# Edge pass of the GNN kernel: scaled leaky-ReLU operand moved to ScalarE through PSUM, deeper MOVED buffer, one-hot reloads on the ACT queue, shifted group pipeline

A Trainium2 kernel in raw Bass, reviewed for correctness before it was run.

## The reference

~~~python
import numpy as np
import jax
import jax.numpy as jnp
def _softmax(x, axis=-1):
    return jax.nn.softmax(x, axis=axis)
def _gelu(x):
    return jax.nn.gelu(x, approximate=True)
def _silu(x):
    return jax.nn.silu(x)
def _sigmoid(x):
    return jax.nn.sigmoid(x)
def _layernorm(x, axis=-1, eps=1e-05):
    m = jnp.mean(x, axis=axis, keepdims=True)
    v = jnp.var(x, axis=axis, keepdims=True)
    return (x - m) / jnp.sqrt(v + eps)
def _scatter_add(tgt, idx, src, axis=0):
    return tgt.at[idx].add(src)
def _segment_sum(src, seg, n):
    return jax.ops.segment_sum(src, seg, n)
kernel_name = 'mk_gnn_preln_d4_gnn_r8_c6eebd'
def setup_inputs(seed: int=0):
    np.random.seed(seed)
    _w = jnp.asarray
    def _rec_inputs():
        import jax
        import jax.numpy as jnp
        _gk = jax.random.key(seed)
        x = -0.000202 + 1 * jax.random.normal(jax.random.fold_in(_gk, 1), (12500, 64), jnp.float32)
        src = jax.random.randint(jax.random.fold_in(_gk, 2), (200000,), 0, 12500, jnp.int32)
        dst = jnp.minimum((12500 * jax.random.uniform(jax.random.fold_in(_gk, 3), (200000,)) ** 2.0).astype(jnp.int32), 99999)
        _o = jnp.argsort(dst, stable=True)
        src = src[_o]
        dst = dst[_o]
        edge_type_4 = jax.random.randint(jax.random.fold_in(_gk, 13), (200000,), 0, 4, jnp.int32)
        edge_weight = jax.random.uniform(jax.random.fold_in(_gk, 14), (200000,), jnp.float32, 0.0, 0.999999)
        return (x, src, dst, edge_type_4, edge_weight)
    x, src, dst, edge_type_4, edge_weight = _rec_inputs()
    def _L0_gnn_setup():
        import jax, jax.numpy as jnp
        import numpy as np
        N_NODES = 12500
        N_EDGES = 200000
        DIM = 64
        key = jax.random.key(seed)
        ks = jax.random.split(key, 5)
        x = jax.random.normal(ks[0], (N_NODES, DIM), dtype=jnp.float32)
        edge_index = jax.random.randint(ks[1], (2, N_EDGES), 0, N_NODES, dtype=jnp.int64)
        scale = 1.0 / np.sqrt(DIM)
        W1 = jax.random.normal(ks[2], (DIM, DIM), dtype=jnp.float32) * scale
        b1 = jnp.zeros((DIM,), dtype=jnp.float32)
        W2 = jax.random.normal(ks[3], (DIM, DIM), dtype=jnp.float32) * scale
        b2 = jnp.zeros((DIM,), dtype=jnp.float32)
        return {'x': x, 'edge_index': edge_index, 'W1': W1, 'b1': b1, 'W2': W2, 'b2': b2}
    _L0_gnn_all = _L0_gnn_setup()
    _L0_gnn_in = {k: v for k, v in _L0_gnn_all.items() if k in ('W1', 'b1', 'W2', 'b2')}
    del _L0_gnn_all
    def _L1_gnn_setup():
        import jax, jax.numpy as jnp
        import numpy as np
        N = 6250
        E = 100000
        H = 64
        K = 4
        STEPS = 4
        def _gru_cell(a, feat, w_ih, w_hh, b_ih, b_hh):
            gi = a @ w_ih.T + b_ih
            gh = feat @ w_hh.T + b_hh
            i_r, i_z, i_n = jnp.split(gi, 3, axis=-1)
            h_r, h_z, h_n = jnp.split(gh, 3, axis=-1)
            r = jax.nn.sigmoid(i_r + h_r)
            z = jax.nn.sigmoid(i_z + h_z)
            n = jnp.tanh(i_n + r * h_n)
            return (1.0 - z) * n + z * feat
        key = jax.random.key(seed)
        ks = jax.random.split(key, 10)
        s = 0.05
        return {'h': jax.random.normal(ks[0], (N, H), jnp.float32), 'W': jax.random.normal(ks[1], (K, H, H), jnp.float32) * s, 'b': jax.random.normal(ks[2], (K, H), jnp.float32) * s, 'w_ih': jax.random.normal(ks[3], (3 * H, H), jnp.float32) * s, 'w_hh': jax.random.normal(ks[4], (3 * H, H), jnp.float32) * s, 'b_ih': jax.random.normal(ks[5], (3 * H,), jnp.float32) * s, 'b_hh': jax.random.normal(ks[6], (3 * H,), jnp.float32) * s, 'src': jax.random.randint(ks[7], (E,), 0, N, dtype=jnp.int32), 'dst': jax.random.randint(ks[8], (E,), 0, N, dtype=jnp.int32), 'etypes': jax.random.randint(ks[9], (E,), 0, K, dtype=jnp.int32)}
    _L1_gnn_all = _L1_gnn_setup()
    _L1_gnn_in = {k: v for k, v in _L1_gnn_all.items() if k in ('W', 'b', 'w_ih', 'w_hh', 'b_ih', 'b_hh')}
    del _L1_gnn_all
    def _L2_gnn_setup():
        import jax, jax.numpy as jnp
        import numpy as np
        N_NODES = 12500
        N_EDGES = 156250
        DIM = 64
        def _gcn_norm(edge_index, num_nodes):
            loop = jnp.arange(num_nodes, dtype=edge_index.dtype)
            row = jnp.concatenate([edge_index[0], loop])
            col = jnp.concatenate([edge_index[1], loop])
            w = jnp.ones(row.shape[0], dtype=jnp.float32)
            deg = jax.ops.segment_sum(w, col, num_segments=num_nodes)
            dinv = jnp.where(deg > 0, jax.lax.rsqrt(deg), 0.0)
            norm = dinv[row] * dinv[col]
            return (row, col, norm)
        def _gcn_conv(h, row, col, norm, W, b, num_nodes):
            h = h @ W
            msg = h[row] * norm[:, None]
            out = jax.ops.segment_sum(msg, col, num_segments=num_nodes)
            return out + b
        key = jax.random.key(seed)
        ks = jax.random.split(key, 7)
        x = jax.random.normal(ks[0], (N_NODES, DIM), dtype=jnp.float32)
        edge_index = jax.random.randint(ks[1], (2, N_EDGES), 0, N_NODES, dtype=jnp.int64)
        edge_weight = jax.random.uniform(ks[2], (N_EDGES,), dtype=jnp.float32)
        s = 1.0 / np.sqrt(DIM)
        W1 = jax.random.uniform(ks[3], (DIM, DIM), dtype=jnp.float32, minval=-s, maxval=s)
        b1 = jnp.zeros((DIM,), dtype=jnp.float32)
        W2 = jax.random.uniform(ks[4], (DIM, DIM), dtype=jnp.float32, minval=-s, maxval=s)
        b2 = jnp.zeros((DIM,), dtype=jnp.float32)
        return {'x': x, 'edge_index': edge_index, 'edge_weight': edge_weight, 'W1': W1, 'b1': b1, 'W2': W2, 'b2': b2}
    _L2_gnn_all = _L2_gnn_setup()
    _L2_gnn_in = {k: v for k, v in _L2_gnn_all.items() if k in ('W1', 'b1', 'W2', 'b2')}
    del _L2_gnn_all
    def _L3_gnn_setup():
        import jax, jax.numpy as jnp
        import numpy as np
        NEG_SLOPE = 0.3
        BN_EPS = 1e-05
        key = jax.random.key(seed)
        k1, k2, k3, k4 = jax.random.split(key, 4)
        N, E, IN_DIM, OUT_DIM = (6250, 100000, 64, 64)
        feature = jax.random.normal(k1, (N, IN_DIM), dtype=jnp.float32)
        edge_index = jax.random.randint(k2, (2, E), 0, N, dtype=jnp.int64)
        lim = 1.0 / np.sqrt(2 * IN_DIM)
        W = jax.random.uniform(k3, (OUT_DIM, 2 * IN_DIM), minval=-lim, maxval=lim, dtype=jnp.float32)
        b = jax.random.uniform(k4, (OUT_DIM,), minval=-lim, maxval=lim, dtype=jnp.float32)
        gamma = jnp.ones((OUT_DIM,), dtype=jnp.float32)
        beta = jnp.zeros((OUT_DIM,), dtype=jnp.float32)
        return {'feature': feature, 'edge_index': edge_index, 'W': W, 'b': b, 'gamma': gamma, 'beta': beta}
    _L3_gnn_all = _L3_gnn_setup()
    _L3_gnn_in = {k: v for k, v in _L3_gnn_all.items() if k in ('W', 'b', 'gamma', 'beta')}
    del _L3_gnn_all
    return {'x': x, 'src': src, 'dst': dst, 'edge_type_4': edge_type_4, 'edge_weight': edge_weight, 'L0_gnn_W1': _L0_gnn_in['W1'], 'L0_gnn_b1': _L0_gnn_in['b1'], 'L0_gnn_W2': _L0_gnn_in['W2'], 'L0_gnn_b2': _L0_gnn_in['b2'], 'L1_gnn_W': _L1_gnn_in['W'], 'L1_gnn_b': _L1_gnn_in['b'], 'L1_gnn_w_ih': _L1_gnn_in['w_ih'], 'L1_gnn_w_hh': _L1_gnn_in['w_hh'], 'L1_gnn_b_ih': _L1_gnn_in['b_ih'], 'L1_gnn_b_hh': _L1_gnn_in['b_hh'], 'L2_gnn_W1': _L2_gnn_in['W1'], 'L2_gnn_b1': _L2_gnn_in['b1'], 'L2_gnn_W2': _L2_gnn_in['W2'], 'L2_gnn_b2': _L2_gnn_in['b2'], 'L3_gnn_W': _L3_gnn_in['W'], 'L3_gnn_b': _L3_gnn_in['b'], 'L3_gnn_gamma': _L3_gnn_in['gamma'], 'L3_gnn_beta': _L3_gnn_in['beta']}
def reference(x, src, dst, edge_type_4, edge_weight, L0_gnn_W1, L0_gnn_b1, L0_gnn_W2, L0_gnn_b2, L1_gnn_W, L1_gnn_b, L1_gnn_w_ih, L1_gnn_w_hh, L1_gnn_b_ih, L1_gnn_b_hh, L2_gnn_W1, L2_gnn_b1, L2_gnn_W2, L2_gnn_b2, L3_gnn_W, L3_gnn_b, L3_gnn_gamma, L3_gnn_beta):
    import jax
    import jax.numpy as jnp
    def _L0_gnn_ref(x, edge_index, W1, b1, W2, b2):
        import jax, jax.numpy as jnp
        import numpy as np
        N_NODES = 12500
        N_EDGES = 200000
        DIM = 64
        src, dst = (edge_index[0], edge_index[1])
        msg = jax.nn.relu(x[src])
        agg = jax.ops.segment_sum(msg, dst, num_segments=x.shape[0])
        h = (1.0 + 0.0) * x + agg
        h = jax.nn.relu(h @ W1 + b1) @ W2 + b2
        return jax.nn.relu(h)
    def _L1_gnn_ref(h, W, b, w_ih, w_hh, b_ih, b_hh, src, dst, etypes):
        import jax, jax.numpy as jnp
        import numpy as np
        N = 6250
        E = 100000
        H = 64
        K = 4
        STEPS = 4
        def _gru_cell(a, feat, w_ih, w_hh, b_ih, b_hh):
            gi = a @ w_ih.T + b_ih
            gh = feat @ w_hh.T + b_hh
            i_r, i_z, i_n = jnp.split(gi, 3, axis=-1)
            h_r, h_z, h_n = jnp.split(gh, 3, axis=-1)
            r = jax.nn.sigmoid(i_r + h_r)
            z = jax.nn.sigmoid(i_z + h_z)
            n = jnp.tanh(i_n + r * h_n)
            return (1.0 - z) * n + z * feat
        num_nodes = h.shape[0]
        def step(feat, _):
            transformed = jnp.einsum('nd,khd->knh', feat, W) + b[:, None, :]
            msgs = transformed[etypes, src]
            a = jax.ops.segment_sum(msgs, dst, num_segments=num_nodes)
            feat = _gru_cell(a, feat, w_ih, w_hh, b_ih, b_hh)
            return (feat, None)
        feat, _ = jax.lax.scan(step, h, None, length=STEPS)
        return feat
    def _L2_gnn_ref(x, edge_index, edge_weight, W1, b1, W2, b2):
        import jax, jax.numpy as jnp
        import numpy as np
        N_NODES = 12500
        N_EDGES = 156250
        DIM = 64
        def _gcn_norm(edge_index, num_nodes):
            loop = jnp.arange(num_nodes, dtype=edge_index.dtype)
            row = jnp.concatenate([edge_index[0], loop])
            col = jnp.concatenate([edge_index[1], loop])
            w = jnp.ones(row.shape[0], dtype=jnp.float32)
            deg = jax.ops.segment_sum(w, col, num_segments=num_nodes)
            dinv = jnp.where(deg > 0, jax.lax.rsqrt(deg), 0.0)
            norm = dinv[row] * dinv[col]
            return (row, col, norm)
        def _gcn_conv(h, row, col, norm, W, b, num_nodes):
            h = h @ W
            msg = h[row] * norm[:, None]
            out = jax.ops.segment_sum(msg, col, num_segments=num_nodes)
            return out + b
        n = x.shape[0]
        row, col, norm = _gcn_norm(edge_index, n)
        h = _gcn_conv(x, row, col, norm, W1, b1, n)
        h = jax.nn.relu(h)
        out = _gcn_conv(h, row, col, norm, W2, b2, n)
        return out
    def _L3_gnn_ref(feature, edge_index, W, b, gamma, beta):
        import jax, jax.numpy as jnp
        import numpy as np
        NEG_SLOPE = 0.3
        BN_EPS = 1e-05
        N = feature.shape[0]
        src, dst = (edge_index[0], edge_index[1])
        x_i = feature[dst]
        x_j = feature[src]
        msg_in = jnp.concatenate([x_i, x_j - x_i], axis=-1)
        h = msg_in @ W.T + b
        mean = jnp.mean(h, axis=0)
        var = jnp.var(h, axis=0)
        h = (h - mean) * jax.lax.rsqrt(var + BN_EPS) * gamma + beta
        h = jnp.where(h >= 0, h, NEG_SLOPE * h)
        summed = jax.ops.segment_sum(h, dst, num_segments=N)
        counts = jax.ops.segment_sum(jnp.ones((h.shape[0],), h.dtype), dst, num_segments=N)
        return summed / jnp.maximum(counts, 1.0)[:, None]
    edge_index = jnp.stack([src, dst])
    h = jnp.maximum(_layernorm(x, axis=-1), 0.0)
    x = x + _L0_gnn_ref(h, edge_index, L0_gnn_W1, L0_gnn_b1, L0_gnn_W2, L0_gnn_b2)
    h = jnp.maximum(_layernorm(x, axis=-1), 0.0)
    x = x + _L1_gnn_ref(h, L1_gnn_W, L1_gnn_b, L1_gnn_w_ih, L1_gnn_w_hh, L1_gnn_b_ih, L1_gnn_b_hh, src, dst, edge_type_4)
    h = jnp.maximum(_layernorm(x, axis=-1), 0.0)
    x = x + _L2_gnn_ref(h, edge_index, edge_weight, L2_gnn_W1, L2_gnn_b1, L2_gnn_W2, L2_gnn_b2)
    h = jnp.maximum(_layernorm(x, axis=-1), 0.0)
    x = x + _L3_gnn_ref(h, edge_index, L3_gnn_W, L3_gnn_b, L3_gnn_gamma, L3_gnn_beta)
    return x
_drawn_inputs = setup_inputs
def setup_inputs(seed=0):
    import zlib
    import numpy as np
    out = dict(_drawn_inputs(seed))
    spreads = {'L0_gnn_b1': (0.0, 0.8),
     'L0_gnn_b2': (0.0, 0.8),
     'L2_gnn_b1': (0.0, 0.8),
     'L2_gnn_b2': (0.0, 0.613),
     'L3_gnn_gamma': (1.0, 0.6),
     'L3_gnn_beta': (0.0, 0.8)}
    factors = {'L1_gnn_w_hh': 4.212,
     'L1_gnn_b_ih': 8.0,
     'L1_gnn_b_hh': 8.0,
     'L2_gnn_W1': 2.731,
     'L3_gnn_b': 64.0,
     'L1_gnn_b': 2.875}
    for name, (base, spread) in spreads.items():
        noise = np.random.default_rng([zlib.crc32(name.encode()), seed]).standard_normal(out[name].shape)
        drawn = base * np.exp(spread * noise) if base else spread * noise
        out[name] = jnp.asarray(drawn.astype(out[name].dtype))
    for name, factor in factors.items():
        out[name] = (out[name] * factor).astype(out[name].dtype)
    return out
~~~

## The kernel before

This version passed the check below.

Parts that the change does not touch are left out, as marked.

~~~python
import math
from contextlib import ExitStack
import concourse.bass as bass
from concourse import mybir
F32 = mybir.dt.float32
I32 = mybir.dt.int32
BF16 = mybir.dt.bfloat16
ALU = mybir.AluOpType
ACT = mybir.ActivationFunctionType
AX_X = mybir.AxisListType.X
P = 128
N = 12500
E = 200000
D = 64
TYPES = 4
STEPS = 4
SLOPE = 0.3
EPS = 1e-5
CH = 2
NB = -(-N // P)
NBX = NB + 2 * CH
NCH = NB // CH
ROWS = -(-E // P)
VISITS = ROWS - 1 + NB
VT = -(-VISITS // P)
GRP = 10
HALF = GRP // 2
PITCH = D + 1
BANK = 512
GROUPS = VISITS // GRP
SPAN = GROUPS // 2
SLOTS = SPAN + NCH
PEEL = 6
RING = 30
RING_ROWS = RING * GRP
BATCHES = -(-ROWS // GRP)
ODD_BATCHES = BATCHES // 2
IN_ROWS = [ROWS - ODD_BATCHES * GRP, ODD_BATCHES * GRP]
REACH = (GRP - 1 + NB - 1) // GRP + 1
BY_GRP = (6554, 16)
BY_SPAN = (3277, 16)
BY_RING = (874, 18)
GIN, GATED, MIXED, CONV, LAST, EDGE = 0, (1, 2, 3), 4, 5, 6, 7
WRITES_SUMS = {GIN: 0, 1: 0, 2: 0, 3: 0, MIXED: 4, CONV: 1}
SUMS_AT = [1]
for _n in range(EDGE):
    SUMS_AT.append(SUMS_AT[-1] + GROUPS + (SLOTS if _n in WRITES_SUMS else 0))
STAT_CH = 14
STAT = -(-GROUPS // STAT_CH) * STAT_CH
QUADS = -(-GRP // 4)
LPG = 4 * QUADS
CHUNK_AT, FREE_AT, LAST_AT, APART_AT = 256, 512, 768, 800
LOADS = 21
S_MEAN, S_VAR, S_ROOT, S_SCALE, S_MIDST, S_TMP, S_SIGN = range(7)
HOLD = 4
TINY = 1e-20
PIECES = [(0, 42), (42, 74), (74, 92), (92, 98)]
FAR = 1 << 20
# ... lines 59 to 65 left out
def gnn_kernel(nc, x, dst_rows, src_cols, type_cols, row_ends, batch_ends, L0_W1, L0_b1, L0_W2, L0_b2, L1_Wt, L1_b,
               L1_wih, L1_whh, L1_bih, L1_bhh, L2_W1, L2_b1, L2_W2, L2_b2, L3_Wt, L3_b, L3_gamma, L3_beta, out):
    def dram(name, shape, dt):
        return nc.dram_tensor(name, shape, dt).ap()
# ... lines 70 to 79 left out
    with ExitStack() as ctx:
        def sb(name, shape, dt=F32):
            return ctx.enter_context(nc.sbuf_tensor(name, shape, dt))
        def sem(name):
            return ctx.enter_context(nc.semaphore(name))
        def sems(*names):
            return [sem(n) for n in names]
        def cut(t, at, shape):
            names = "abcd"[:len(shape)]
            lens = dict(zip(names[1:], shape[1:]))
            return t[:, at:at + math.prod(shape)].rearrange(f"p ({' '.join(names)}) -> p {' '.join(names)}", **lens)
        ps = ctx.enter_context(nc.psum_tensor("ps", [P, 8 * BANK], F32))
        RINGF = sb("RINGF", [P, RING_ROWS * PITCH])
        A = sb("A", [P, NBX * P])
        DLOC = sb("DLOC", [P, VT * P])
        IDX = sb("IDX", [P, VT * P], I32)
        IDX4 = sb("IDX4", [P, VT * P], I32)
        LISTS = sb("LISTS", [P, GROUPS * LPG], I32)
        OH = sb("OH", [P, 2, GRP, P])
        TEMP = sb("TEMP", [P, 4736])
        ZERO = sb("ZERO", [1, BANK], BF16)
        CNT = sb("CNT", [P, NBX])
        DINV = sb("DINV", [P, NBX])
        SA = sb("SA", [P, NBX])
        SB = sb("SB", [P, NBX])
        IDENT = sb("IDENT", [P, P])
        IOTAR = sb("IOTAR", [P, P])
        VIS = sb("VIS", [P, VT])
        BND = sb("BND", [P, NB])
        ENDS = sb("ENDS", [P, VT], I32)
        ENDF = sb("ENDF", [P, VT])
        CNTB = sb("CNTB", [P, NB])
        TS = sb("TS", [P, NB])
        IOB = sb("IOB", [P, NB])
        BJ = sb("BJ", [P, VT])
        BJ128 = sb("BJ128", [P, VT])
        TJF = sb("TJF", [P, VT])
        TJ = sb("TJ", [P, VT], I32)
        BT = sb("BT", [VT, P], I32)
        WHEN = sb("WHEN", [P, 2, NCH], I32)
        TWICE = sb("TWICE", [P, NCH])
        TURN = sb("TURN", [P, NCH], I32)
        HITS = sb("HITS", [P, 2, NCH])
        DUE = sb("DUE", [P, 2])
        LASTROW = sb("LASTROW", [P, BATCHES], I32)
        ONES = sb("ONES", [P, P])
        NONE = sb("NONE", [P, CH, D])
        XS = sb("XS", [P, 2, CH, D])
        XIN = sb("XIN", [P, 2, CH, D])
        EPSC = sb("EPSC", [P, 1])
        WG = sb("WG", [P, 4 * D])
        BG = sb("BG", [1, 2, 4 * D])
        BG3 = sb("BG3", [PITCH, CH * 4 * D], BF16)
        ONE16 = sb("ONE16", [PITCH, P], BF16)
        WT = sb("WT", [PITCH, TYPES * D])
# ... lines 135 to 140 left out
        BC = sb("BC", [P, 5, D])
        ST = sb("ST", [P, 7, D])
        Af = A[:, :]
        A3 = Af.rearrange("p (b f) -> p b f", f=P)
        SUMS, FEAT = A3[:, 0:NB, 0:D], A3[:, 0:NB, D:P]
# ... lines 146 to 148 left out
        FIRST, CHUNK, FREE, LASTS, APART = (MORE[:, at:at + n] for at, n in (
            (0, GROUPS), (CHUNK_AT, SLOTS), (FREE_AT, BATCHES), (LAST_AT, 2), (APART_AT, SLOTS // 2)))
        PICK = cut(TEMP, 0, [2, CH, P])
        XG = cut(TEMP, 512, [2, CH * P])
        XT = cut(TEMP[0:PITCH, :], 1024, [2, CH * P])
        R1 = cut(TEMP[0:PITCH, :], 1536, [2, CH * P])
        RZ = cut(TEMP, 2048, [2, CH, P])
        NN = cut(TEMP, 2560, [2, CH, D])
        NEXT = cut(TEMP, 2816, [2, CH, D])
        DZ = cut(TEMP, 3072, [CH, D])
        CEN = cut(TEMP, 3200, [2, CH, D])
        SQ = cut(TEMP, 3456, [CH, D])
        TW = cut(TEMP, 3584, [2, CH * TYPES * D])
        LN = cut(TEMP, 4608, [2, 4, CH])
        OHf = OH[:, :, :, :].rearrange("p a u e -> p (a u e)")
        BELOW = cut(TEMP, 0, [NB, VT])
        EB = OHf[:, 0:VT * P].bitcast(I32).rearrange("p (g e) -> p g e", g=VT)
        DL16 = OHf[:, VT * P:VT * P + VT * P // 2].bitcast(BF16).rearrange("p (g e) -> p g e", g=VT)
        DVIS = cut(TEMP, 0, [VT, P])
        LOW = RINGF[:, NB * D:NB * D + VT * P].bitcast(I32)
        BLK = TEMP[0:1, 0:VT * P].bitcast(I32)
        VROW = TEMP[0:1, VT * P:VT * P + VISITS].bitcast(I32).rearrange("a (g u) -> a g u", u=GRP)
        KTMP = OHf[0:1, 0:VISITS].bitcast(I32).rearrange("a (g u) -> a g u", u=GRP)
        MASK = IDX4[:, :].bitcast(F32)
        AT = SLOT1
        OTS = cut(TEMP, 0, [2, GRP, P])
        DROW = TEMP[:, 2 * GRP * P:3 * GRP * P].bitcast(BF16).rearrange("p (h u e) -> p h u e", h=2, u=GRP)
        TOTALS = cut(TEMP, 3 * GRP * P, [2, P])
        JOINED, SQUARED = (OHf[:, k * 2 * GRP * D:(k + 1) * 2 * GRP * D].rearrange(
            "p (h u f) -> p h u f", h=2, u=GRP) for k in range(2))
        LOADED, ACTED, REST = (cut(RINGF, k * HOLD * GRP * D, [HOLD, GRP, D]) for k in range(3))
        MOVED = cut(RINGF, 14 * GRP * D + NB * D, [2, GRP, D])
        LOW16 = RINGF[:, 12 * GRP * D:14 * GRP * D].bitcast(BF16).rearrange("p (k u f) -> p k u f", k=HOLD, u=GRP)
        X3 = cut(RINGF, 14 * GRP * D, [NB, D])
        HIGH16, MID16 = (t.rearrange("p k u f -> p (k u f)").bitcast(BF16).rearrange(
            "p (k u f w) -> p k u f w", k=HOLD, u=GRP, w=2)[:, :, :, :, 1] for t in (ACTED, REST))
        SHORT = TEMP[:, 1536:1536 + GRP * P].bitcast(BF16).rearrange("p (h u e) -> p h u e", h=2, u=GRP)
        OH16 = OHf.bitcast(BF16).rearrange("p (k u e) -> p k u e", k=HOLD, u=GRP)
        def bank(k):
            return ps[:, k * BANK:(k + 1) * BANK]
        places = ps[:, 0:4 * BANK].rearrange("p (h a c) -> p h a c", h=2, a=2)
        ps_g = places[:, :, :, 0:HALF * PITCH].rearrange("p h a (u f) -> p h a u f", u=HALF)
        ps_u = places[:, :, :, 0:HALF * D].rearrange("p h a (u f) -> p h a u f", u=HALF)
        ps_ramp = [bank(2 * h)[:, BANK - P:BANK] for h in range(2)]
        ps_t, ps_t2 = bank(4)[:, 0:CH * P], bank(4)[:, CH * P:]
        ps_gate = [bank(5 + k).rearrange("p (c f) -> p c f", c=CH) for k in range(2)]
        ps_hid = [bank(5 + k)[0:D, 0:CH * P] for k in range(2)]
        ps_x = [bank(5 + k)[:, CH * P:CH * P + CH * D].rearrange("p (c f) -> p c f", c=CH) for k in range(2)]
        ps_b = [bank(5 + k)[:, 0:D] for k in range(2)]
        ps_type = bank(7).rearrange("p (c f) -> p c f", c=CH)
        ps_conv = bank(7)[:, 0:CH * D].rearrange("p (c f) -> p c f", c=CH)
        ps_vu = bank(7)[:, 0:CH * P].rearrange("p (c f) -> p c f", c=CH)
        ps_stat = [bank(4 + w)[:, 0:2 * STAT] for w in range(2)]
        ps_lane = bank(7)[:, 0:1]
        ps_mid = bank(6)[:, 0:D]
        ends_in, x_in, w_in, typ_in, more_in = sems("ends_in", "x_in", "w_in", "typ_in", "more_in")
        iota_done, vnum_set, dve_done, below, totals, rows_known, rows_in = sems(
            "iota_done", "vnum_set", "dve_done", "below", "totals", "rows_known", "rows_in")
        cols_done, turned, tabled, blk_out, blk_in, loc_set, dloc_cast, dloc_out, due_set, due_turned = sems(
            "cols_done", "turned", "tabled", "blk_out", "blk_in", "loc_set", "dloc_cast", "dloc_out", "due_set",
            "due_turned")
        centred, squared, varred, rooted, normed, idx_set, table_out = sems(
            "centred", "squared", "varred", "rooted", "normed", "idx_set", "table_out")
        pool_go, pe_go, dve_go, act_go = sems("pool_go", "pe_go", "dve_go", "act_go")
        weights_set, root_deg, more_clear, at_in = sems("weights_set", "root_deg", "more_clear", "at_in")
        rows_gated = sems("rows_gated0", "rows_gated1")
        rows_other = sems("rows_other0", "rows_other1")
        onehot = sems("onehot0", "onehot1")
        batch_in, ring_free, product, sums, table_ready = sems(
            "batch_in", "ring_free", "product", "sums", "table_ready")
        s_picked, s_turned, s_copied, s_gated = sems("s_picked", "s_turned", "s_copied", "s_gated")
        s_relu, s_hidden, s_sig, s_pre, s_tanh, s_mix = sems(
            "s_relu", "s_hidden", "s_sig", "s_pre", "s_tanh", "s_mix")
        s_xs, s_sum, s_cen, s_sq, s_root, s_rstd, s_feat = sems(
            "s_xs", "s_sum", "s_cen", "s_sq", "s_root", "s_rstd", "s_feat")
        s_turned2, s_copied2, s_made, s_typed, s_conv = sems(
            "s_turned2", "s_copied2", "s_made", "s_typed", "s_conv")
        sent = sems("sent0", "sent1")
        x_come, x_out = sems("x_come0", "x_come1"), sems("x_out0", "x_out1")
        x3_in, x_held = sems("x3_in", "x_held")
        kept_out, short_out, drow_in = (sems(f"{n}0", f"{n}1") for n in ("kept_out", "short_out", "drow_in"))
        kept_in, short_in = (sems(*(f"{n}{k}" for k in range(HOLD))) for n in ("kept_in", "short_in"))
        short_set = sem("short_set")
        stat_wide, stat_sum, stat_var, stat_root, mask_set = sems(
            "stat_wide", "stat_sum", "stat_var", "stat_root", "mask_set")
        e_turned, e_picked, e_joined, e_squared, e_counted = (
            sem(f"e_{n}") for n in ("turned", "picked", "joined", "squared", "counted"))
        e_moved, e_acted, e_rest, e_low, e_product, e_added = (
            sem(f"e_{n}") for n in ("moved", "acted", "rest", "low", "product", "added"))
        e_zeroed, e_weighed = sems("e_zeroed", "e_weighed")
        result, stored = sems("result", "stored")
        block = ctx.enter_context(nc.Block())
        def rows_of(n):
            return (rows_gated, n - 1) if 1 <= n <= STEPS else (rows_other, max(0, n - STEPS))
        def positions(eng, span, *stages):
            def stages_at(p, i, r, tail):
                for lag, stage in stages:
                    odd = (r - lag) % 2
                    if isinstance(p, int):
                        if 0 <= p - lag < SLOTS:
                            stage(p - lag, odd, (p - lag) // 2, tail)
                    else:
                        stage(p - lag, odd, i + (r - lag - odd) // 2, tail)
            for p in range(PEEL):
                span(p)
                stages_at(p, p // 2, p % 2, False)
            with eng.Fori(PEEL // 2, SPAN // 2) as i:
                for r in range(2):
                    span(2 * i + r)
                    stages_at(2 * i + r, i, r, False)
            span(SPAN - 1)
            stages_at(SPAN - 1, SPAN // 2, 0, False)
            stages_at(SPAN, SPAN // 2, 1, True)
            with eng.Fori(SPAN // 2 + 1, SLOTS // 2) as i:
                for r in range(2):
                    stages_at(2 * i + r, i, r, True)
            for p in range(SLOTS, SLOTS + max(lag for lag, _ in stages)):
                stages_at(p, p // 2, p % 2, True)
        def groups_apart(eng, body):
            for h in range(2):
                body(h, h, 0)
            with eng.Fori(1, SPAN) as i:
                for h in range(2):
                    body(2 * i + h, h, i)
        def groups_in_fours(body):
            def of(eng):
                for g in range(6):
                    body(g, g % 2, g % HOLD, g // 2, g // HOLD)
                with eng.Fori(0, (GROUPS - 6) // HOLD) as j:
                    for r in range(HOLD):
                        body(HOLD * j + 6 + r, r % 2, (6 + r) % HOLD, 2 * j + 3 + r // 2,
                             j + (6 + r) // HOLD)
            return of
        def later(v, least=1):
            return not isinstance(v, int) or v >= least
        def group_cols(t, g):
            return t[:, bass.ds(g * GRP, GRP)]
        def chunk_of(t, c):
            return t[:, bass.ds(c, CH), :]
        def by_block(table, width):
            return table.rearrange("(p b t) f -> p b (t f)", p=P, b=NBX, t=width // D)
        @block.sync
        def _(sp):
            sp.dma_start(ENDS[:, :], row_ends).then_inc(ends_in, 16)
            sp.dma_start(X0, x[:, 0:NB, :]).then_inc(x_in, 16)
            sp.dma_start(IDX[:, :], src_cols).then_inc(typ_in, 16)
            sp.dma_start(IDX4[:, :], type_cols).then_inc(typ_in, 16)
            loads = [(W01[:, :], L0_W1), (B01[:, :], L0_b1.rearrange("(p a) -> p a", a=1)),
# ... lines 297 to 320 left out
            for n in range(EDGE):
# ... lines 322 to 325 left out
                def free(b):
                    groups = sp.value_load(FREE[:, bass.ds(b - RING, 1)], min_val=1, max_val=GROUPS)
                    sp.wait_ge(product, n * GROUPS + groups)
                    sp.sem_inc(ring_free, 1)
                with sp.Fori(0, RING // 2 - 1) as i:
                    for h in range(2):
                        come(h, i * GRP + GRP)
                with sp.Fori(RING // 2 - 1, ODD_BATCHES - 1) as i:
                    for h in range(2):
                        come(h, i * GRP + GRP)
# ... lines 336 to 347 left out
                                     "a (g u) -> a g u", u=GRP)).then_inc(at_in, 16)
            def load_row(g, h):
                sp.dma_start(DROW[:, h, :, :].rearrange("p u e -> p (u e)"),
                             dloc_dram[bass.ds(g * GRP, GRP), :].rearrange("u e -> (u e)").partition_broadcast(P)
                             ).then_inc(drow_in[h], 16)
            def keep(g, h):
                sp.wait_ge(e_joined, g + 1)
                sp.dma_start(kept[:, bass.ds(g * GRP, GRP), :], JOINED[:, h, :, :]).then_inc(kept_out[h], 16)
            def load_and_keep(g, h):
                sp.wait_ge(e_turned, g - 1)
                load_row(g, h)
                keep(g - 2, h)
            def load_short(g, k):
                sp.dma_start(OH16[:, k, :, :], shorts[:, bass.ds(g * GRP, GRP), :]).then_inc(short_in[k], 16)
            for h in range(2):
                sp.wait_ge(sent[h], EDGE * (8 * SLOTS))
            for h in range(2):
                load_row(h, h)
            with sp.Fori(1, SPAN) as i:
                for h in range(2):
                    load_and_keep(2 * i + h, h)
            for h in range(2):
                keep(GROUPS - 2 + h, h)
            def load_back(g, k):
                sp.dma_start(LOADED[:, k, :, :], kept[:, bass.ds(g * GRP, GRP), :]).then_inc(kept_in[k], 16)
            def load_group(g, h, k, i, q):
                if later(g, HOLD):
                    sp.wait_ge(e_moved, g - HOLD + 1)
                    load_back(g, k)
                    sp.wait_ge(e_product, g - HOLD + 1)
                    load_short(g, k)
            for g in range(HOLD):
                sp.wait_ge(kept_out[g % 2], (g // 2 + 1) * 16)
                load_back(g, g)
            sp.wait_ge(e_counted, GROUPS)
            for h in range(2):
                sp.wait_ge(kept_out[h], SPAN * 16)
            for g in range(HOLD):
                load_short(g, g)
            for h in range(2):
                sp.wait_ge(x_out[h], SLOTS * 16)
            sp.dma_start(X3, x_last[:, 0:NB, :]).then_inc(x3_in, 16)
            groups_in_fours(load_group)(sp)
            for k, (first, last) in enumerate(PIECES):
                sp.wait_ge(result, k + 1)
                sp.dma_start(out[:, first:last, :], X3[:, first:last, :]).then_inc(stored, 16)
            sp.wait_ge(stored, 16 * len(PIECES))
        @block.gpsimd
        def _(pool):
            kw = dict(allow_small_or_imprecise_dtypes=True)
            nc.gpsimd.iota(IOTAR[:, :], [[1, P]], base=0, channel_multiplier=0, **kw).then_inc(iota_done, 1)
            nc.gpsimd.iota(VIS[:, :], [[P, VT]], base=0, channel_multiplier=1, **kw).then_inc(iota_done, 1)
            nc.gpsimd.iota(BND[:, :], [[P, NB]], base=P, channel_multiplier=0, **kw).then_inc(iota_done, 1)
            nc.gpsimd.iota(IOB[:, :], [[1, NB]], base=1, channel_multiplier=0, **kw).then_inc(iota_done, 1)
            nc.gpsimd.iota(VROW, [[GRP, GROUPS], [1, GRP]], base=0, channel_multiplier=0).then_inc(vnum_set, 1)
            nc.gpsimd.iota(TWICE[:, :], [[CH, NCH]], base=-CH * NCH, channel_multiplier=0, **kw).then_inc(vnum_set, 1)
            nc.gpsimd.iota(TURN[:, :], [[1, NCH]], base=0, channel_multiplier=0).then_inc(vnum_set, 1)
# ... lines 405 to 410 left out
            def gather(n, table, index, pitch):
                rows, turn = rows_of(n)
                for b in range(BATCHES):
                    h = b % 2
                    if b >= 2:
                        pool.wait_ge(rows[h], turn * (16 * IN_ROWS[h]) + (b // 2) * (16 * GRP))
                        pool.sem_inc(batch_in if n == EDGE else pool_go, 1)
                    if b >= RING and n < EDGE:
                        pool.wait_ge(ring_free, n * (BATCHES - RING) + b - RING + 1)
                        pool.sem_inc(pool_go, 1)
                    elif b >= RING:
                        pool.wait_ge(e_joined, min(b - RING + REACH, GROUPS))
                        pool.sem_inc(pool_go, 1)
                    for k in range(b * GRP, min((b + 1) * GRP, ROWS)):
# ... lines 425 to 449 left out
            def split(g, h, k, i, q):
                pool.wait_ge(e_acted, g + 1)
                nc.gpsimd.tensor_tensor(REST[:, k, :, :], ACTED[:, k, :, :], HIGH16[:, k, :, :], ALU.subtract
                                        ).then_inc(e_rest, 1)
# ... lines 454 to 458 left out
        def _(act):
# ... lines 460 to 467 left out
            act.wait_ge(turned, 1)
            nc.scalar.copy(DLOC[:, :], ps[:, 0:VT * P]).then_inc(tabled, 1)
            act.wait_ge(turned, 2)
            nc.scalar.copy(BT[:, :], bank(4)[0:VT, 0:P]).then_inc(tabled, 1)
# ... lines 472 to 546 left out
            for n in GATED:
                positions(act, no_groups, (1, gates(n)), (0, copied(n, P)), (1, bent(n)), (3, typed(n)),
                          (3, send(n, tab_gated[(n + 1) % 2], TYPES * D, s_typed, n)), (2, copied2(n, ACT.Copy)))
            for h in range(2):
                act.wait_ge(x_out[h], SLOTS // 2 * 16)
            positions(act, no_groups, (1, gates(MIXED)), (0, copied(MIXED, P)), (2, spread(1)),
                      (1, bent(MIXED)), (2, root(1)), (3, copied2(MIXED, ACT.Copy)), (0, fetch),
                      (4, send(MIXED, tab_gcn[0], D, s_conv, 0)))
            def shorten(p):
                for h in range(2):
                    g = 2 * p + h
                    act.wait_ge(onehot[h], CONV * SPAN + p + 1)
                    if later(p, 1):
                        act.wait_ge(short_out[h], p * 16)
                    nc.scalar.activation(SHORT[:, h, :, :], OH[:, h, :, :], ACT.Copy).then_inc(short_set, 1)
                    act.wait_ge(short_set, g + 1)
                    nc.scalar.dma_start(shorts[:, bass.ds(g * GRP, GRP), :], SHORT[:, h, :, :]
                                        ).then_inc(short_out[h], 16)
            positions(act, shorten, (0, copied2(CONV, ACT.Relu)), (1, send(CONV, tab_gcn[1], D, s_conv, 1)))
            positions(act, no_groups, (1, copied2(LAST, ACT.Copy)), (0, spread(2)), (0, root(2)), (0, store(x_last, 2)),
                      (2, send(LAST, tab_edge, D, s_conv, 2)))
            def square(g, h):
                act.wait_ge(e_joined, g + 1)
                nc.scalar.activation(SQUARED[:, h, :, :], JOINED[:, h, :, :], ACT.Square).then_inc(e_squared, 1)
            for h in range(2):
                square(h, h)
            with act.Fori(1, SPAN) as i:
                for h in range(2):
                    square(2 * i + h, h)
            act.wait_ge(stat_var, 1)
            nc.scalar.activation(ST[:, S_ROOT, :], ST[:, S_VAR, :], ACT.Sqrt, bias=EPSC[:, 0:1]).then_inc(stat_root, 1)
            act.wait_ge(e_moved, 1)
            def weigh(b):
                nc.scalar.activation(A3[:, bass.ds(b, 1), D:P], ST[:, S_SCALE:S_SCALE + 1, :], ACT.Copy,
                                     scale=CNT[:, bass.ds(b, 1)]).then_inc(e_weighed, 1)
            def zero_places(g, h, k, i, q):
                if later(g, 2):
                    act.wait_ge(e_added, g)
                nc.scalar.activation(places[:, h, :, 0:HALF * PITCH], NONE[:, :, 0:1].broadcast_to([P, 2, HALF * PITCH]),
                                     ACT.Copy).then_inc(e_zeroed, 1)
                if isinstance(g, int):
                    for b in range(3 * g, 3 * g + 3):
                        weigh(b)
                elif h == 0:
                    weigh(i + 15)
            groups_in_fours(zero_places)(act)
        @block.tensor
        def _(pe):
            pe.wait_ge(below, 1)
            nc.tensor.matmul(ps[:, 0:NB], ONES[:, :], CNTB[:, :], start=True, stop=True).then_inc(totals, 1)
            pe.wait_ge(due_set, 1)
            for k in range(2):
                ins = nc.tensor.matmul(bank(5)[0:1, k * P:(k + 1) * P], DUE[:, k:k + 1], IDENT[:, :], start=True,
                                       stop=True)
            ins.then_inc(due_turned, 1)
            pe.wait_ge(cols_done, 1)
            for g in range(VT):
                ins = nc.tensor.transpose(ps[:, g * P:(g + 1) * P], DVIS[:, g, :], IDENT[:, :])
            ins.then_inc(turned, 1)
            nc.tensor.transpose(bank(4)[0:VT, 0:P], BJ128[:, :], IDENT[:, :]).then_inc(turned, 1)
            def load_many(table, g, most):
                values = []
                for q in range(QUADS):
                    _, regs = nc.values_load_multi_w_load_instructions(
                        table[:, bass.ds(g * LPG + 4 * q, 4)], engines=[mybir.EngineType.PE], min_val=0,
                        max_val=most, skip_runtime_bounds_check_because="at most ten blocks in a group")
                    values += list(regs)
                return values[:GRP]
            def zero(base):
                for k in range(2):
                    nc.tensor.matmul(ps[:, base + k * BANK:base + k * BANK + HALF * PITCH], ZERO[:, 0:P],
                                     ZERO[:, 0:HALF * PITCH], start=True, stop=True)
            def accumulate(base, place, width, onehots_, rows_):
                return nc.tensor.matmul(ps[:, base:][:, bass.ds(place, width)], onehots_, rows_, start=False,
                                        stop=False, skip_group_check=True)
            def products(n, width, slots, pitch):
                def group(p, h):
# ... lines 624 to 626 left out
                    needed = pe.value_load(LOC[:, bass.ds(g * LPG + GRP, 1)], min_val=1, max_val=BATCHES)
                    pe.wait_ge(onehot[h], n * SPAN + p + 1)
                    pe.sem_inc(pe_go, 1)
                    zero(base)
# ... lines 631 to 638 left out
            def turn(n, width, lag):
                def stage(s, odd, i, tail):
# ... lines 641 to 645 left out
                    if later(s, lag + 1) or n:
                        pe.wait_ge(s_copied2, n * SLOTS + (max(0, s - lag) if isinstance(s, int) else s - lag))
                        pe.sem_inc(pe_go, 1)
                    for k in range(CH):
# ... lines 650 to 738 left out
            def total_group(g, h):
# ... lines 740 to 742 left out
                for w, table in enumerate((JOINED, SQUARED)):
                    for u in range(0, GRP, 2):
                        ins = nc.tensor.matmul(ps_stat[w][:, bass.ds(2 * g, 2)],
                                               table[:, h, u:u + 2, :].rearrange("p u f -> p (u f)"),
                                               MASK[:, bass.ds(g * GRP + u, 2)], start=False, stop=False,
                                               skip_group_check=True)
                ins.then_inc(e_counted, 1)
            pick_u(0, 0)
            total_group(0, 0)
# ... lines 752 to 760 left out
            ins.then_inc(stat_sum, 1)
            pe.wait_ge(e_moved, 1)
            def sum_group(g, h, k, i, q):
                base = 2 * BANK * h
                at = load_many(LOC, g, BANK + (HALF - 1) * PITCH)
                pe.wait_ge(short_in[k], q * 16 + 16)
                pe.sem_inc(pe_go, 1)
                pe.wait_ge(e_zeroed, g + 1)
                pe.sem_inc(pe_go, 1)
                pe.wait_ge(e_low, g + 1)
                for u in range(GRP):
                    for part in (HIGH16[:, k, u, :], MID16[:, k, u, :], LOW16[:, k, u, :]):
                        ins = accumulate(base, at[u], D, OH16[:, k, u, :], part)
                ins.then_inc(e_product, 1)
            groups_in_fours(sum_group)(pe)
        @block.vector
        def _(dve):
# ... lines 778 to 782 left out
            V = nc.vector
# ... lines 784 to 825 left out
            link(V.reciprocal(SB[:, 0:NB], SB[:, 0:NB]))
            V.scalar_tensor_tensor(SUMS, H, 0.0, over_f(SB), ALU.max, ALU.mult).then_inc(normed, 1)
            dve.wait_ge(rows_in, 16 * VT)
            for g in range(VT):
# ... lines 830 to 933 left out
            def sum_edges(n):
                def span(p):
                    for h in range(2):
                        g = 2 * p + h
                        into, counts = window(g)
                        dve.wait_ge(product, n * GROUPS + g + 1)
                        dve.sem_inc(dve_go, 1)
                        dve.wait_ge(sums, summed(n, p, False) - 2 + h)
# ... lines 942 to 949 left out
                if n == LAST:
                    dve.wait_ge(short_set, GROUPS)
                for h in range(2):
                    onehots(h, h).then_inc(onehot[h], 1)
# ... lines 954 to 998 left out
            def after_mlp(s, odd, i, tail):
# ... lines 1000 to 1002 left out
                if later(s, 2):
                    dve.wait_ge(x_out[odd], i * 16)
                    dve.sem_inc(dve_go, 1)
                V.scalar_tensor_tensor(XS[:, odd, :, :], ps_x[odd], 0.0, held, ALU.max, ALU.add).then_inc(s_xs, 1)
                centre(0, s, odd)
            def pre(n):
# ... lines 1009 to 1017 left out
            def mixed(n, s, odd, feat, at):
                gate = ps_gate[odd]
                dve.wait_ge(s_tanh, (n - 1) * SLOTS + s + 1)
                V.tensor_tensor(gate[:, :, D:2 * D], feat, gate[:, :, 0:D], ALU.subtract).then_inc(s_mix, 1)
                dve.wait_ge(s_mix, at + 1)
                V.tensor_tensor(DZ, gate[:, :, D:2 * D], RZ[:, odd, :, D:2 * D], ALU.mult).then_inc(s_mix, 1)
# ... lines 1024 to 1045 left out
            def convolved(n, turn, lag):
                def stage(s, odd, i, tail):
# ... lines 1048 to 1052 left out
                    dve.sem_inc(dve_go, 1)
                    dve.wait_ge(sums, SUMS_AT[n] + (GROUPS if tail else 2 * (s + lag) + 2) + s)
                    V.tensor_tensor(sums_of(c), ps_conv, by, ALU.mult).then_inc(sums, 1)
                    V.tensor_tensor(TW[:, odd, 0:CH * D].rearrange("p (c f) -> p c f", c=CH), ps_conv, by, ALU.mult
# ... lines 1057 to 1104 left out
            for h in range(2):
                dve.sem_inc(dve_go, 1)
                dve.wait_ge(short_out[h], SPAN * 16)
            V.tensor_copy(ps_lane, VIS[:, 0:1])
            link(V.tensor_scalar(MASK, DLOC[:, :], 0.0, None, ALU.is_ge))
# ... lines 1110 to 1127 left out
            def join(g, h, i):
# ... lines 1129 to 1132 left out
                if later(g, 2):
                    dve.wait_ge(kept_out[h], i * 16)
                    dve.sem_inc(dve_go, 1)
                    dve.wait_ge(e_counted, g - 1)
                    dve.sem_inc(dve_go, 1)
                dve.wait_ge(batch_in, EDGE * BATCHES + needed)
# ... lines 1139 to 1151 left out
            bias, gamma, beta = (BC[:, k, :] for k in (2, 3, 4))
            dve.wait_ge(e_counted, GROUPS)
            parts = STAT // STAT_CH
            for w in range(2):
# ... lines 1156 to 1165 left out
            dve.wait_ge(stat_sum, 1)
            link(V.tensor_scalar(ST[:, S_MEAN, :], ps[:, 0:D], 1.0 / E, None, ALU.mult))
            link(V.tensor_scalar(ST[:, S_VAR, :], ps[:, D:2 * D], 1.0 / E, None, ALU.mult))
            link(V.tensor_tensor(ST[:, S_TMP, :], ST[:, S_MEAN, :], ST[:, S_MEAN, :], ALU.mult))
            link(V.tensor_tensor(ST[:, S_VAR, :], ST[:, S_VAR, :], ST[:, S_TMP, :], ALU.subtract))
            V.tensor_scalar(ST[:, S_VAR, :], ST[:, S_VAR, :], 0.0, None, ALU.max).then_inc(stat_var, 1)
            link(V.tensor_tensor(ST[:, S_MEAN, :], ST[:, S_MEAN, :], bias, ALU.add))
            dve.wait_ge(stat_root, 1)
            link(V.reciprocal(ST[:, S_SCALE, :], ST[:, S_ROOT, :]))
            link(V.tensor_tensor(ST[:, S_SCALE, :], ST[:, S_SCALE, :], gamma, ALU.mult))
            link(V.tensor_scalar(ST[:, S_SCALE, :], ST[:, S_SCALE, :], TINY, None, ALU.max))
            link(V.reciprocal(ST[:, S_TMP, :], ST[:, S_SCALE, :]))
            link(V.tensor_tensor(ST[:, S_TMP, :], ST[:, S_TMP, :], beta, ALU.mult))
            link(V.tensor_tensor(ST[:, S_MIDST, :], ST[:, S_MEAN, :], bias, ALU.subtract))
            link(V.tensor_tensor(ST[:, S_MIDST, :], ST[:, S_MIDST, :], ST[:, S_TMP, :], ALU.subtract))
            link(V.tensor_copy(ps_mid, ST[:, S_MIDST, :]))
            for h in range(2):
                dve.wait_ge(kept_out[h], SPAN * 16)
                dve.sem_inc(dve_go, 1)
            def edge_add(g, h):
                into, _ = window(g)
                dve.wait_ge(e_product, g + 1)
                dve.sem_inc(dve_go, 1)
                dve.wait_ge(e_added, g + 1)
                V.tensor_tensor(into, into, ps_g[:, h, :, :, 0:D], ALU.add).then_inc(e_added, 1)
            middle = ps_mid.unsqueeze(1).broadcast_to([P, GRP, D])
            def sum_step(g, h, k, i, q):
                real = not isinstance(g, int) or g < GROUPS
                if real:
                    dve.wait_ge(kept_in[k], q * 16 + 16)
                    V.tensor_tensor(MOVED[:, h, :, :], LOADED[:, k, :, :], middle, ALU.subtract).then_inc(e_moved, 1)
                if later(g, 4):
                    edge_add(g - 4, h)
                if real:
                    dve.wait_ge(e_moved, g + 1)
                    V.scalar_tensor_tensor(ACTED[:, k, :, :], MOVED[:, h, :, :], SLOPE, MOVED[:, h, :, :], ALU.mult,
                                           ALU.max).then_inc(e_acted, 1)
            groups_in_fours(sum_step)(dve)
            for g in range(GROUPS, GROUPS + 2):
                sum_step(g, g % 2, g % HOLD, 0, 0)
            for h in range(2):
                edge_add(GROUPS - 2 + h, h)
            dve.wait_ge(e_added, GROUPS + 1)
            dve.sem_inc(dve_go, 1)
            dve.wait_ge(x3_in, 16)
            dve.sem_inc(dve_go, 1)
            dve.wait_ge(e_weighed, NB)
            for first, last in PIECES:
                part = slice(first, last)
                link(V.tensor_tensor(SUMS[:, part, :], SUMS[:, part, :], FEAT[:, part, :], ALU.mult))
                V.tensor_tensor(X3[:, part, :], X3[:, part, :], SUMS[:, part, :], ALU.add).then_inc(result, 1)
def kernel(**inputs):
    import numpy as np
    import concourse.bacc as bacc
    from concourse.bass_utils import run_bass_kernel_spmd
    a = {k: np.asarray(v) for k, v in inputs.items()}
# ... lines 1222 to 1244 left out
    args = {k: nc.dram_tensor(k, v.shape, mybir.dt.from_np(v.dtype), kind="ExternalInput").ap()
            for k, v in arrays.items()}
    out = nc.dram_tensor("out", (P, NB, D), F32, kind="ExternalOutput").ap()
# ... lines 1248 to 1251 left out
~~~

## The change

The final edge pass should put less work on VectorE and SP. ScalarE now computes `SLOPE * MOVED` into two PSUM banks that the statistics no longer need, so VectorE needs only a plain max to form `ACTED`. `MOVED` grows to `HOLD` slots so that the activation of a group can run one step after its subtraction. The one-hot reloads move to the ACT DMA queue behind the zeroing of the accumulators, and the last four groups are peeled from the loop.

~~~diff
--- before.py
+++ after.py
@@ -176,9 +176,9 @@
         TOTALS = cut(TEMP, 3 * GRP * P, [2, P])
         JOINED, SQUARED = (OHf[:, k * 2 * GRP * D:(k + 1) * 2 * GRP * D].rearrange(
             "p (h u f) -> p h u f", h=2, u=GRP) for k in range(2))
         LOADED, ACTED, REST = (cut(RINGF, k * HOLD * GRP * D, [HOLD, GRP, D]) for k in range(3))
-        MOVED = cut(RINGF, 14 * GRP * D + NB * D, [2, GRP, D])
+        MOVED = cut(RINGF, 14 * GRP * D + NB * D, [HOLD, GRP, D])
         LOW16 = RINGF[:, 12 * GRP * D:14 * GRP * D].bitcast(BF16).rearrange("p (k u f) -> p k u f", k=HOLD, u=GRP)
         X3 = cut(RINGF, 14 * GRP * D, [NB, D])
         HIGH16, MID16 = (t.rearrange("p k u f -> p (k u f)").bitcast(BF16).rearrange(
             "p (k u f w) -> p k u f w", k=HOLD, u=GRP, w=2)[:, :, :, :, 1] for t in (ACTED, REST))
@@ -200,8 +200,10 @@
         ps_vu = bank(7)[:, 0:CH * P].rearrange("p (c f) -> p c f", c=CH)
         ps_stat = [bank(4 + w)[:, 0:2 * STAT] for w in range(2)]
         ps_lane = bank(7)[:, 0:1]
         ps_mid = bank(6)[:, 0:D]
+        ps_third = ps[:, 4 * BANK:6 * BANK].rearrange("p (a c) -> p a c", a=2)[:, :, 0:HALF * D].rearrange(
+            "p a (u f) -> p a u f", u=HALF)
         ends_in, x_in, w_in, typ_in, more_in = sems("ends_in", "x_in", "w_in", "typ_in", "more_in")
         iota_done, vnum_set, dve_done, below, totals, rows_known, rows_in = sems(
             "iota_done", "vnum_set", "dve_done", "below", "totals", "rows_known", "rows_in")
         cols_done, turned, tabled, blk_out, blk_in, loc_set, dloc_cast, dloc_out, due_set, due_turned = sems(
@@ -234,9 +236,9 @@
         e_turned, e_picked, e_joined, e_squared, e_counted = (
             sem(f"e_{n}") for n in ("turned", "picked", "joined", "squared", "counted"))
         e_moved, e_acted, e_rest, e_low, e_product, e_added = (
             sem(f"e_{n}") for n in ("moved", "acted", "rest", "low", "product", "added"))
-        e_zeroed, e_weighed = sems("e_zeroed", "e_weighed")
+        e_zeroed, e_weighed, e_third = sems("e_zeroed", "e_weighed", "e_third")
         result, stored = sems("result", "stored")
         block = ctx.enter_context(nc.Block())
         def rows_of(n):
             return (rows_gated, n - 1) if 1 <= n <= STEPS else (rows_other, max(0, n - STEPS))
@@ -273,15 +275,19 @@
         def groups_in_fours(body):
             def of(eng):
                 for g in range(6):
                     body(g, g % 2, g % HOLD, g // 2, g // HOLD)
-                with eng.Fori(0, (GROUPS - 6) // HOLD) as j:
+                with eng.Fori(0, (GROUPS - 6) // HOLD - 1) as j:
                     for r in range(HOLD):
                         body(HOLD * j + 6 + r, r % 2, (6 + r) % HOLD, 2 * j + 3 + r // 2,
                              j + (6 + r) // HOLD)
+                for g in range(GROUPS - HOLD, GROUPS):
+                    body(g, g % 2, g % HOLD, g // 2, g // HOLD)
             return of
         def later(v, least=1):
             return not isinstance(v, int) or v >= least
+        def by_half(t):
+            return t.rearrange("p (a u) f -> p a u f", a=2)
         def group_cols(t, g):
             return t[:, bass.ds(g * GRP, GRP)]
         def chunk_of(t, c):
             return t[:, bass.ds(c, CH), :]
@@ -356,10 +362,8 @@
             def load_and_keep(g, h):
                 sp.wait_ge(e_turned, g - 1)
                 load_row(g, h)
                 keep(g - 2, h)
-            def load_short(g, k):
-                sp.dma_start(OH16[:, k, :, :], shorts[:, bass.ds(g * GRP, GRP), :]).then_inc(short_in[k], 16)
             for h in range(2):
                 sp.wait_ge(sent[h], EDGE * (8 * SLOTS))
             for h in range(2):
                 load_row(h, h)
@@ -373,18 +377,13 @@
             def load_group(g, h, k, i, q):
                 if later(g, HOLD):
                     sp.wait_ge(e_moved, g - HOLD + 1)
                     load_back(g, k)
-                    sp.wait_ge(e_product, g - HOLD + 1)
-                    load_short(g, k)
             for g in range(HOLD):
                 sp.wait_ge(kept_out[g % 2], (g // 2 + 1) * 16)
                 load_back(g, g)
-            sp.wait_ge(e_counted, GROUPS)
             for h in range(2):
                 sp.wait_ge(kept_out[h], SPAN * 16)
-            for g in range(HOLD):
-                load_short(g, g)
             for h in range(2):
                 sp.wait_ge(x_out[h], SLOTS * 16)
             sp.dma_start(X3, x_last[:, 0:NB, :]).then_inc(x3_in, 16)
             groups_in_fours(load_group)(sp)
@@ -572,25 +571,50 @@
                 square(h, h)
             with act.Fori(1, SPAN) as i:
                 for h in range(2):
                     square(2 * i + h, h)
+            def load_short(g, k):
+                nc.scalar.dma_start(OH16[:, k, :, :], shorts[:, bass.ds(g * GRP, GRP), :]).then_inc(short_in[k], 16)
+            act.wait_ge(e_counted, GROUPS)
+            for h in range(2):
+                act.wait_ge(kept_out[h], SPAN * 16)
+            for g in range(HOLD):
+                load_short(g, g)
             act.wait_ge(stat_var, 1)
             nc.scalar.activation(ST[:, S_ROOT, :], ST[:, S_VAR, :], ACT.Sqrt, bias=EPSC[:, 0:1]).then_inc(stat_root, 1)
             act.wait_ge(e_moved, 1)
             def weigh(b):
                 nc.scalar.activation(A3[:, bass.ds(b, 1), D:P], ST[:, S_SCALE:S_SCALE + 1, :], ACT.Copy,
                                      scale=CNT[:, bass.ds(b, 1)]).then_inc(e_weighed, 1)
-            def zero_places(g, h, k, i, q):
+            def third(g, k):
+                act.wait_ge(e_moved, g + 1)
+                if later(g):
+                    act.wait_ge(e_acted, g)
+                nc.scalar.activation(ps_third, by_half(MOVED[:, k, :, :]), ACT.Copy, scale=SLOPE).then_inc(e_third, 1)
+            def zero_places(g, h):
                 if later(g, 2):
                     act.wait_ge(e_added, g)
                 nc.scalar.activation(places[:, h, :, 0:HALF * PITCH], NONE[:, :, 0:1].broadcast_to([P, 2, HALF * PITCH]),
                                      ACT.Copy).then_inc(e_zeroed, 1)
-                if isinstance(g, int):
+            def prepare(g, h, k, i, q):
+                if not isinstance(g, int) or g < GROUPS:
+                    third(g, k)
+                if later(g, 3):
+                    zero_places(g - 3, 1 - h)
+                    if later(g, 5) and (not isinstance(g, int) or g < GROUPS + 1):
+                        load_short(g - 1, (k + 3) % HOLD)
+                if not isinstance(g, int):
+                    if h == 0:
+                        weigh(i + 15)
+                elif 6 <= g < GROUPS:
+                    if h == 0:
+                        weigh(i + 15)
+                elif g < 6:
                     for b in range(3 * g, 3 * g + 3):
                         weigh(b)
-                elif h == 0:
-                    weigh(i + 15)
-            groups_in_fours(zero_places)(act)
+            groups_in_fours(prepare)(act)
+            for g in range(GROUPS, GROUPS + 3):
+                prepare(g, g % 2, g % HOLD, 0, 0)
         @block.tensor
         def _(pe):
             pe.wait_ge(below, 1)
             nc.tensor.matmul(ps[:, 0:NB], ONES[:, :], CNTB[:, :], start=True, stop=True).then_inc(totals, 1)
@@ -1192,20 +1216,21 @@
             def sum_step(g, h, k, i, q):
                 real = not isinstance(g, int) or g < GROUPS
                 if real:
                     dve.wait_ge(kept_in[k], q * 16 + 16)
-                    V.tensor_tensor(MOVED[:, h, :, :], LOADED[:, k, :, :], middle, ALU.subtract).then_inc(e_moved, 1)
-                if later(g, 4):
-                    edge_add(g - 4, h)
-                if real:
-                    dve.wait_ge(e_moved, g + 1)
-                    V.scalar_tensor_tensor(ACTED[:, k, :, :], MOVED[:, h, :, :], SLOPE, MOVED[:, h, :, :], ALU.mult,
-                                           ALU.max).then_inc(e_acted, 1)
+                    V.tensor_tensor(MOVED[:, k, :, :], LOADED[:, k, :, :], middle, ALU.subtract).then_inc(e_moved, 1)
+                if later(g) and (not isinstance(g, int) or g <= GROUPS):
+                    if later(g, 5):
+                        dve.wait_ge(e_product, g - 4)
+                        dve.sem_inc(dve_go, 1)
+                    dve.wait_ge(e_third, g)
+                    V.tensor_tensor(by_half(ACTED[:, (k + 3) % HOLD, :, :]), by_half(MOVED[:, (k + 3) % HOLD, :, :]), ps_third,
+                                    ALU.max).then_inc(e_acted, 1)
+                if later(g, 5):
+                    edge_add(g - 5, 1 - h)
             groups_in_fours(sum_step)(dve)
-            for g in range(GROUPS, GROUPS + 2):
+            for g in range(GROUPS, GROUPS + 5):
                 sum_step(g, g % 2, g % HOLD, 0, 0)
-            for h in range(2):
-                edge_add(GROUPS - 2 + h, h)
             dve.wait_ge(e_added, GROUPS + 1)
             dve.sem_inc(dve_go, 1)
             dve.wait_ge(x3_in, 16)
             dve.sem_inc(dve_go, 1)
~~~

## The check

The check is the build for the chip, then a run in the instruction-level simulator with its race detector on. The run must end, and the outputs must be finite and agree with the reference within bounds. The ways it can end:

A. it passes
B. a data race: two accesses to the same memory (SBUF, PSUM or DRAM) that nothing orders, a PSUM bank conflict among them
C. a semaphore race: a wait that different increments can meet, or an increment or clear that is not ordered with a wait and can change what the wait sees
D. deadlock or hang: instructions wait on each other for ever, whether the build finds the cycle, the simulator stops, or the run times out
E. NaN or inf turns up in an output or on the way
F. wrong values: finite, but they differ from the reference by more than the check allows
G. a read of memory that was never written or still holds another tile's data, or an access out of bounds
H. the build refuses the kernel: no space, an operand or instruction that the hardware rules do not allow, or a check of the builder such as low-precision accumulation
I. the chip stops the program with an error

## The review, before the run

Constants: GROUPS=166, HOLD=4, GRP=10, D=64, NB=98, RINGF=19500 words per partition.

**Loop split.** Groups 0..5 are peeled. `Fori(0, 39)` covers 6..161 and the new tail covers 162..165. `i` and `q` equal g//2 and g//4 in all three parts.

**MOVED.** It spans words 15232..17792, after X3 (8960..15232) and inside RINGF. The added words were ring rows. Their last readers are the joins, which VectorE has seen finished through `e_counted` and `kept_out`.
- Slot k is rewritten at step g+4. Its readers are `third(g)` and the max at step g+1, which waits `e_third` >= g+1.
- That max is itself covered: `third(g+1)` waits `e_acted` >= g+1, and VectorE waits for `third(g+1)` at step g+2.
- Dropping `dve.wait_ge(e_moved, g + 1)` is safe, because `e_third` >= g implies that ScalarE saw `e_moved` >= g.

**ps_third (banks 4, 5).** `ps_stat` was consumed before the first `e_moved`, and `third(0)` waits for that. ScalarE rewrites only after `act.wait_ge(e_acted, g)`, and VectorE reads only after `dve.wait_ge(e_third, g)`. TensorE stays in banks 0..3 and `ps_mid` is in bank 6, so there is no bank collision. The max has a single PSUM input, and the views are [P,2,5,64] on every side.

**ACTED, REST, LOW16.** At step g slot (g-1)%4 is overwritten after `e_product` >= g-4, which means product g-5 is done. That product waited for `e_low`, so Pool's reads are finished too. At g=5 the wait is 1, which is right.

**places.** `prepare(g)` zeroes group g-3 in bank pair 1-h after `e_added` >= g-3. With the starting count of one, implied by the existing final wait of GROUPS+1, this means add g-5 is done. Zeroing runs over 0..165, the last three in the extra calls 166..168. VectorE adds g-5, also 0..165, ending at step 170.

**OH16 and short_in.** Groups 0..3 are loaded after `e_counted` and `kept_out`. `prepare(5..166)` then loads 4..165. Each slot matches: at g=166, k=2 gives slot 1 = 165%4.
- The reload of g-1 needs product g-5 finished. Its only guard is the `e_added` wait inside the preceding `zero_places(g-3)`, which is enough by program order.
- The DRAM tensor `shorts` is complete, because VectorE waited `short_out` before the joins that lead to `e_counted`.
- Each `short_in[k]` has one DMA in flight, since the next is issued only after the product that waited for the previous one.

**SP.** It no longer waits `e_counted`, but its remaining targets are LOADED and X3 in RINGF. These are free once all the joins are done, and `keep` waited for that.

**Deadlock.** Product g needs `zero(g)` in `prepare(g+3)`. That needs the max of g+2 and the add of g-2, both at VectorE step g+3. Those need only product g-2. Product g is first demanded at step g+5, so there is slack. At the start, the max of group 4 needs product 0, whose zeroing sits in `prepare(3)`, before ScalarE waits for that max in `prepare(5)`. At the end, `zero(165)` needs add 163, whose `zero(163)` is in `prepare(166)`. No cycle.

**weigh.** Groups 0..5 give blocks 0..17, the loop gives 18..95, and the tail gives 96 and 97. That is 98, matching `e_weighed`.

**Numerics and space.** The result is max(x, 0.3x) in fp32 as before, then the same three-way bf16 split. One semaphore is added and no SBUF tensor.

**Least trusted place.** `load_short(g - 1, ...)` in `prepare` has no wait of its own. It relies on a DMA trigger staying behind a wait placed before an earlier ScalarE instruction. If that wait were fused into the activation and the trigger ran ahead, OH16 would be overwritten under TensorE. A program-order model of the engine accepts it.

Chances: A 0.86, B 0.06, C 0.01, D 0.03, E 0.005, F 0.015, G 0.005, H 0.01, I 0.005.

Forecast: A.

## The result

The version passed the check. It also gave the right result on a Trainium2 chip.

## Which parts matter

Each of these was run through the same check:

- the change without its part at lines 360 to 378 (from `def load_short(g, k):`) of the kernel before: failed with a data race ("RaceCondition: Single-core race (core 0) / READ(OH) without proper synchronization with prior op WRITE(OH) that updates short_in0 to 48, but this READ only waited on short_in0 >= 32. The prior op is SDMA packets on HWDGE queue of Activation (qActDynamicHW) engines 0,1,2,3,4,5,6,7,8,9,10,11,12,13,14,15 (#1490 on engine 0). / Prior Instruction I-47045 : ACT DMACopy out=[dt.bfloat16@OH_set:[[5120, 128], [1, 1280]]] in=[dt.bfloat16@shorts_set+5120:[[212480, 128], [1, 1280]]] queue=qActDynamicHW mode=Copy oob_is_err=True cce_op=AluOpType.bypass single_packet=")
- the change without its part at lines 582 to 1207 (from `def zero_places(g, h, k, i, q):`) of the kernel before: was refused by the build ("IndexError: For AP AP { tensor: Py(0x7f5f5981d760), offset: Int(0), ap: BoxedI64Pairs([[13056, 128], [128, 102], [1, 128]]), const_val: None, runtime_checks: RuntimeChecks(None), dep_tracking_offset: None }, index DynSlice(start=486, size=1, step=1), with start_max=486, for dimension 1 is out of range [0, 102). This range may be overly conservative - you can refine it with nc.s_assert_within/ge/le() /   line 598, in _: groups_in_fours(zero_places)(act) /   line 284, in of: body(g, g % 2, g % HOLD, g // 2, g // HOLD)")

## Why

The result is A. The two partial runs show what fails at two of the risky places; the rest is argued from the code.

**One-hot reloads.** TensorE's `pe.wait_ge(short_in[k], q * 16 + 16)` counts exactly one 16-increment DMA per group in a slot.
- ScalarE loads groups 0 to 3 up front. It then loads groups 4 to 165 in `prepare`, under `later(g, 5) and (not isinstance(g, int) or g < GROUPS + 1)`.
- The run that kept SP's loads beside ScalarE's failed with a race: the read "only waited on short_in0 >= 32" while a write took it to 48. Source offset 5120 is 4 × 1280, so that write is the load of group 4 into slot 0.
- Group 4 has q = 1 and waits for 32, and ScalarE's load of group 0 and SP's load of group 4 already reach 32. Deleting SP's copies is therefore part of the change's correctness, not tidying. The Trainium skill's "DMA: Bandwidth & Descriptors" describes a related hazard: DMAs that share a semaphore can fill a count meant for another.

**Reuse of a one-hot slot.** `load_short(g - 1, (k + 3) % HOLD)` has no wait of its own. `zero_places(g - 3, 1 - h)` just before it waits for `e_added` >= g - 3. With the starting count of one implied by `dve.wait_ge(e_added, GROUPS + 1)`, add g - 5 has finished. `edge_add` had waited for product g - 5, the slot's last reader. For g up to 165 the `act.wait_ge(e_acted, g)` in `third(g)`, earlier in the same `prepare`, covers the slot too, because the max of group g - 1 had waited for product g - 5. At g = 166 there is no `third`, and issuing the load before `zero_places` would weaken the guard by one group (not run).

**Peeled groups.** The loop makes 39 trips over groups 6 to 161, and groups 162 to 165 now arrive as Python integers. The old body read `isinstance(g, int)` as "one of the first six".
- With the peel kept and that part of the change left out, the build refused `start=486`, which is 3 × 162, against 102 blocks.
- `elif 6 <= g < GROUPS` sends these groups to `weigh(i + 15)`, giving blocks 96 and 97. The total is 18 + 78 + 2 = 98, which matches `dve.wait_ge(e_weighed, NB)`.

**The PSUM product.** `ps_third` is a single buffer in banks 4 and 5.
- ScalarE rewrites it after `act.wait_ge(e_acted, g)`. VectorE reads it after `dve.wait_ge(e_third, g)`.
- The statistics in those banks were consumed before the first `e_moved`, which ScalarE waits for.
- The matmuls of `sum_group` stay in banks 0 to 3. The max has only one PSUM input, as the skill's "PSUM — Partial Sum Buffer" requires.
- Dropping the `e_acted` wait would let group g overwrite group g - 1 under its reader (not run).

**`ACTED`.** The max of group g - 1 overwrites the slot of group g - 5. `dve.wait_ge(e_product, g - 4)` means product g - 5 is done. A count one lower would not cover it (not run).

**Drain.** VectorE runs five extra steps, so maxes cover 0 to 165 and adds cover 0 to 165. ScalarE runs three extra, so zeroings cover 0 to 165.

**Not settled.** The second partial run stopped at the `weigh` index, so it says nothing about the PSUM handoff, the `e_product` wait or the drain. Nothing shows whether `MOVED` needs all four slots. No speed is shown.

## On a chip

The simulator pass alone leaves open whether real engine timing respects each PSUM handoff: the Trainium skill's "PSUM — Partial Sum Buffer" says two engines in one bank and quadrant at the same time raise an error and can corrupt data. In the code the `e_third` and `e_acted` waits keep ScalarE and VectorE apart in banks 4 and 5. The reported right result on a Trainium2 chip agrees with that, though nothing shown says how many runs it covers.

## The review in hindsight

The review forecast A and was right. The deciding step was the place it trusted least: it traced the unguarded `load_short` to the `e_added` wait inside the preceding `zero_places(g-3)`, then to product g-5, and found the slot free.

It also checked that "Each `short_in[k]` has one DMA in flight". The first partial run breaks exactly that property, with SP and ScalarE both loading, and a race follows.

Its count of `weigh` calls, "Groups 0..5 give blocks 0..17, the loop gives 18..95, and the tail gives 96 and 97", covers what the second partial run breaks. It did not remark that peeling changes what `isinstance(g, int)` means, but its count already included the branch that deals with this.

The largest remaining chance, 0.06 on B, is the way the half-moved load failed. One slip shows: the review called the `e_added` wait the reload's only guard, though up to g = 165 the `e_acted` wait in `third(g)` covers the slot as well.

## What to carry to other kernels

When a DMA stream moves from one issuing engine to another, check that the old issuer is gone: a wait of one increment per group can be met early if both still run, as the first partial run showed. When iterations are peeled from a device loop, reread every `isinstance(g, int)` test in every body that shares the helper, because the peeled indices take the integer branch. Count each indexed helper over prologue, loop and tail against the final wait.
